# A change to a kernel

A Trainium2 kernel in raw Bass. Each change is traced through the code before it is run; then its result is given, and at the end why.

## The inputs

From the reference program:

~~~python
kernel_name = 'mk_vit_tower_cls_d2_tok_img768_r4_ea8677'
~~~

The reference program's inputs, by name, type and shape:

~~~text
x: float32 [32, 3, 96, 96]
cls_tok: float32 [1, 1, 192]
L0_tok_W: float32 [768, 192]
L0_tok_b: float32 [192]
L0_tok_positions: float32 [1, 192, 14, 14]
L0_tok_cls_embedding: float32 [1, 1, 192]
L0_attn_A_w1: float32 [192, 384]
L0_attn_A_b1: float32 [384]
L0_attn_A_w2: float32 [384, 16]
L0_attn_A_b2: float32 [16]
L0_attn_B_w1: float32 [192, 384]
L0_attn_B_b1: float32 [384]
L0_attn_B_w2: float32 [384, 16]
L0_attn_B_b2: float32 [16]
L0_attn_C_w1: float32 [192, 384]
L0_attn_C_b1: float32 [384]
L0_attn_C_w2: float32 [384, 16]
L0_attn_C_b2: float32 [16]
L0_attn_d_w1: float32 [192, 192]
L0_attn_d_b1: float32 [192]
L0_attn_d_w2: float32 [192, 192]
L0_attn_d_b2: float32 [192]
L0_attn_D_param: float32 [192]
L0_attn_log_dt: float32 [192]
L0_ffn_Wr: float32 [8, 192]
L0_ffn_Wi: float32 [8, 768, 192]
L0_ffn_bi: float32 [8, 768]
L0_ffn_Wo: float32 [8, 192, 768]
L0_ffn_bo: float32 [8, 192]
L1_attn_down_W: float32 [192, 96]
L1_attn_down_b: float32 [96]
L1_attn_up_W: float32 [96, 192]
L1_attn_up_b: float32 [192]
L1_attn_f_in_W: float32 [96, 384]
L1_attn_f_conv_w: float32 [192, 4]
L1_attn_f_conv_b: float32 [192]
L1_attn_f_xproj_W: float32 [192, 56]
L1_attn_f_dt_W: float32 [24, 192]
L1_attn_f_dt_b: float32 [192]
L1_attn_f_A_log: float32 [192, 16]
L1_attn_f_D: float32 [192]
L1_attn_f_out_W: float32 [192, 96]
L1_attn_f_ln_g: float32 [96]
L1_attn_f_ln_b: float32 [96]
L1_attn_b_in_W: float32 [96, 384]
L1_attn_b_conv_w: float32 [192, 4]
L1_attn_b_conv_b: float32 [192]
L1_attn_b_xproj_W: float32 [192, 56]
L1_attn_b_dt_W: float32 [24, 192]
L1_attn_b_dt_b: float32 [192]
L1_attn_b_A_log: float32 [192, 16]
L1_attn_b_D: float32 [192]
L1_attn_b_out_W: float32 [192, 96]
L1_attn_b_ln_g: float32 [96]
L1_attn_b_ln_b: float32 [96]
L1_ffn_router_w: float32 [8, 192]
L1_ffn_router_b: float32 [8]
L1_ffn_expert_w: float32 [8, 192, 192]
L1_ffn_expert_b: float32 [8, 192]
~~~

## The kernel

This version passes the check below. Parts that the changes do not touch are left out, as marked.

~~~python
import numpy as np
import concourse.bass as bass
from concourse import mybir
from contextlib import ExitStack
BATCH, SEQ, D = 32, 38, 192
GROUPS = 4
IMG = BATCH // GROUPS
T = IMG * SEQ
HALF = T // 2
GRID = 6
NP = GRID * GRID
KP, PDIM = 6, 128
DM, DR = 128, 64
PK = T + HALF
NSEQ = PK // SEQ
NS = 16
NC = 2
STEPS = NS // NC
FB = 128 // NS
QB = 2
# ... lines 21 to 27 stand in the diff
BN, RANK = 96, 24
TILES, TW = 3, 102
STARTS = (0, 101, 202)
EPS = 1e-5
A_MIN, A_MAX = 1e-13, 3e22
RESTART = 1e16
PAIRS = GROUPS * TILES * TW * 2
CAP_BLOCKS = -(-GROUPS * TILES * TW // 128)
BLOCKS = (PAIRS + EXPERTS * 127) // 128
assert BLOCKS % 3 == 0
SCATTERS = 16 * (2 * TILES + 1)
M_CHAIN = 17
NBLK = 128
def _layout(widths):
    at, out = 0, {}
    for name, width in widths:
        out[name] = (at, width)
        at += width
    return out, at
PAD = DM + DR + 2 * DR
W128A = [
    ("tok_W", KP * D), ("posm", NP), ("posr", NP), ("tok_b", 2), ("cls_m", 2), ("cls_r", 2),
    ("log_dt", 2), ("sign", 1), ("fAlog", FEAT_BLOCKS), ("bAlog", FEAT_BLOCKS),
    ("m1_w", 1344), ("m1_b", 11), ("m2_w0", 6 * NBLK), ("m2_w1", 3 * NBLK), ("m2_b", 2),
    ("d_b2", 2), ("D0", 2),
]
W128 = [
    ("ident", 128), ("gsum", 128 + MAIN_BLOCKS - 1), ("gsumr", 128 + DR + REST_BLOCKS - 1), ("d_w2", PAD), ("rank", EXPERTS),
    ("r_w", EXPERTS), ("eoff", EXPERTS), ("blk", CAP_BLOCKS), ("below", EXPERTS * EXPERTS), ("bid", BLOCKS), ("tri", TW),
    ("down", BN), ("down_b", 1), ("up", D), ("up_b", 2),
# ... lines 58 to 62 left out
W128 += [("er_w", EXPERTS), ("er_b", 1), ("ew", EXPERTS * D), ("eb", D)]
# ... lines 64 to 72 left out
    def __init__(self, sem, per_group, start=0):
        self.sem, self.per_group, self.start = sem, per_group, start
    def after(self, g, k):
        return g * self.per_group + (self.start + k)
def later(signal):
    return Signal(signal.sem, signal.per_group, GROUPS * signal.per_group)
class Stage:
    pass
def vit_tower(nc, x_p, c128a, c64a, c128, c64, sel_d, ex_m, ex_r, ex_b, out_m, out_r):
    fp32, bf16, i32, u32 = mybir.dt.float32, mybir.dt.bfloat16, mybir.dt.int32, mybir.dt.uint32
    ALU, ACT, AX = mybir.AluOpType, mybir.ActivationFunctionType, mybir.AxisListType
    with ExitStack() as ctx:
# ... lines 85 to 109 left out
        def cm(name, a=0, b=None, p=128, p0=0):
            buf, (at, width) = (CMA, ATA[name]) if name in ATA else (CM, AT[name])
            return buf[p0:p, at + a:at + (width if b is None else b)]
# ... lines 113 to 119 left out
        P, M, Q = Stage(), Stage(), Stage()
# ... lines 121 to 123 left out
        def residual_buffers(s, name):
            s.Hm, s.HrK = sb(name + "_Hm", [128, T]), sb(name + "_Hr", [128, T])
            s.Xm, s.XrK = sb(name + "_Xm", [128, T]), sb(name + "_Xr", [128, T])
            s.Hr, s.Xr = s.HrK[0:DR, :], s.XrK[0:DR, :]
# ... lines 128 to 167 left out
        Om = sb("Om", [128, T])
        Or = sb("Or", [DR, T])
        dAK, BBK = (sb(x, [128, SLOTS * QB * T]) for x in ("dA", "BB"))
# ... lines 171 to 184 left out
        dAq, BBq = (x[:, :].rearrange("p (a b t) -> p a b t", a=SLOTS, b=QB) for x in (dAK, BBK))
# ... lines 186 to 210 left out
        L.Hm, L.Hr, L.HrK, L.XrK, L.SQrK = P.Hm, P.Hr, P.HrK, M.XrK, P.SQrK
        HBm, HBr = HID[:, 0, :], HID[0:DR, 1, :]
        PS = ctx.enter_context(nc.psum_tensor("PS", [128, 8, 512], fp32))
# ... lines 214 to 221 left out
        h_md = nc.dram_tensor("h_md", [GROUPS, DM, T], fp32, kind="Internal").ap()
        h_rd = nc.dram_tensor("h_rd", [GROUPS, DR, T], fp32, kind="Internal").ap()
        keep_d = nc.dram_tensor("keep_d", [GROUPS, TW, TILES * (2 * EXPERTS + 4)], fp32, kind="Internal").ap()
# ... lines 225 to 234 left out
        stored, out_free = sig("stored", 32), sig("out_free", 1)
# ... lines 236 to 242 left out
        def gate_signals(s, n):
            s.logits_mm, s.logits_ready, s.logits_T = sig(n + "_logits_mm", 1), sig(n + "_logits_ready", 1), sig(n + "_logits_T", 1)
            s.gap_ready, s.ratio_ready = sig(n + "_gap_ready", 1), sig(n + "_ratio_ready", 1)
            s.acc_started, s.back_T = sig(n + "_acc_started", 1), sig(n + "_back_T", 1)
# ... lines 247 to 258 left out
        Q.gates_ready, Q.gates_T, Q.gates_T_ready, Q.bias_mm = (sig("q_" + x, 1) for x in ("gates_ready", "gates_T", "gates_T_ready", "bias_mm"))
        scan_signals(P, "p", 1)
        Q.w_ready = sig("q_w_ready", 2)
        rows_written = sig("rows_written", 2 * 96)
        landed = [sig(f"landed{i}", 2 * 32 * QSTEPS // SLOTS) for i in range(SLOTS)]
        b_times_w, decay_ready = sig("b_times_w", 2 * QSTEPS), sig("decay_ready", 2 * QSTEPS)
        q_scanned, q_product, q_summed = (sig(x, 2 * QSTEPS) for x in ("q_scanned", "q_product", "q_summed"))
        bc_mm, bc_copied, y_taken = sig("bc_mm", 4), sig("bc_copied", 4), sig("y_taken", 2)
        P.residual, M.residual, Q.residual = sig("p_residual", 1), sig("m_residual", 1), sig("q_residual", 1)
        P.chain, M.chain, Q.chain = sig("p_chain", 6), sig("m_chain", M_CHAIN), sig("q_chain", 19)
# ... lines 269 to 275 left out
        t_mm, xt_copied, wide_mm, gelu_ready = sig("t_mm", 1), sig("xt_copied", 1), sig("wide_mm", 2), sig("gelu_ready", 2)
        narrow_mm, y_copied = sig("narrow_mm", 1), sig("y_copied", 1)
        rows_ready, rows_chain, mixed = sig("rows_ready", 1), sig("rows_chain", 3), sig("mixed", TILES)
        final = Signal(sem("final"), 1, start=1)
        tok_mm = sig("tok_mm", 2)
        hid_mm, hid_ready = sig("hid_mm", 11), sig("hid_ready", 11)
        abs_ready = sig("abs_ready", 1)
        delta_mm, delta_ready, packed_x = sig("delta_mm", 1), sig("delta_ready", 1), sig("packed_x", 1)
        a_bc = sig("a_bc", STEPS)
        ap_ready, b_times_a = sig("ap_ready", STEPS), sig("b_times_a", STEPS)
        lin_mm, lin_acc = sig("lin_mm", TILES * EXPERTS // 2), sig("lin_acc", TILES * EXPERTS)
        shift_ready, shift_exp = sig("shift_ready", 1), sig("shift_exp", 1)
        bott_mm, bott_ready = sig("bott_mm", 1), sig("bott_ready", 1)
        in_mm, in_copied, conv_ready, u_ready = sig("in_mm", 2), sig("in_copied", 2), sig("conv_ready", 2), sig("u_ready", 2)
        dt24_mm, dt24_ready, dt_mm, dt_raw = sig("dt24_mm", 2), sig("dt24_ready", 2), sig("dt_mm", 2), sig("dt_raw", 2)
        abs_dt, exp_dt, log_dt_ready = sig("abs_dt", 2), sig("exp_dt", 2), sig("log_dt_ready", 2)
        y_gated, out_mm, out_copied = sig("y_gated", 2), sig("out_mm", 2), sig("out_copied", 2)
        bn_mean, bn_centred, bn_squares, bn_var = sig("bn_mean", 2), sig("bn_centred", 2), sig("bn_squares", 2), sig("bn_var", 2)
        bn_log, bn_rstd, bn_done = sig("bn_log", 2), sig("bn_rstd", 2), sig("bn_done", 2)
        y_sum, up_proj = sig("y_sum", 1), sig("up_proj", 1)
        block = ctx.enter_context(nc.Block())
        TURN_BANK, OUT_BANK, WIDE_BANK = 0, 1, 2
        HALF_FT = FT // 2
        def seqs(ap):
            return ap.rearrange("p (s t) -> p s t", t=SEQ)
        PARTS = [(slice(0, 128), slice(0, T), slice(0, T), slice(0, DM)),
                 (slice(0, DR), slice(T, PK), slice(0, HALF), slice(DM, D)),
                 (slice(DR, 128), slice(T, PK), slice(HALF, T), slice(DM, D))]
        MAIN_REST = (slice(0, T), slice(T, PK))
# ... lines 305 to 311 stand in the diff
        def over_blocks(eng, body):
            for p in range(3):
                body(0, p)
            with eng.Fori(1, BLOCKS // 3 - 1) as i:
                for p in range(3):
                    body(i, p)
            for p in range(3):
                body(BLOCKS // 3 - 1, p)
        def second_pass(eng, part_a, part_b):
# ... lines 321 to 327 stand in the diff
            part_b(GROUPS - 1, GROUPS - 2, None)
            part_a(None, GROUPS - 1)
            part_b(None, GROUPS - 1, None)
        def landings(k, c):
            return k * (QSTEPS // SLOTS) + c // SLOTS + 1
        def follower(i, p):
            return (i, p + 1) if p < 2 else (i + 1, 0)
        def previous(i, p):
            return (i, p - 1) if p else (i - 1, 2)
        def is_end(b):
            return isinstance(b, int) and b == BLOCKS - 1
        def early(b, n):
            return isinstance(b, int) and b < n
        def is_first(g):
            return isinstance(g, int) and g == 0
        def is_last(g):
            return isinstance(g, int) and g == GROUPS - 1
        @block.sync
        def _(sp):
            sp.dma_start(xp[:, :, :], x_p[0, :, :, :]).then_inc(s_x, 16)
            sp.dma_start(CMA, c128a[:, :]).then_inc(s_const[0], 16)
            sp.dma_start(CRA[0:DR, :], c64a[:, :]).then_inc(s_const[0], 16)
            for i in range(3):
                a, b = SEG128[i], SEG128[i + 1]
                sp.dma_start(CM[:, a:b], c128[:, a:b]).then_inc(s_const[i], 16)
                a, b = SEG64[i], SEG64[i + 1]
                sp.dma_start(CR[0:DR, a:b], c64[:, a:b]).then_inc(s_const[i], 16)
            sp.wait_ge(prep_pool, 2)
            zeros = slots_d.rearrange("(p j r) n -> p j (r n)", p=128, j=8)
            for j in range(8):
                sp.dma_start(zeros[:, j, :], ZERO).then_inc(s_zero, 16)
            def first(s, p, m):
                if m is not None:
                    sp.wait_ge(scan_out.sem, scan_out.after(m, 1))
                    sp.dma_start(h_md[bass.ds(m, 1), :, :].rearrange("g p t -> p (g t)"), M.Hm[:, :]).then_inc(h_stored.sem, 16)
                    sp.dma_start(h_rd[bass.ds(m, 1), :, :].rearrange("g p t -> p (g t)"), M.Hr[:, :]).then_inc(h_stored.sem, 16)
                if p is not None and not is_last(p):
                    sp.wait_ge(tok_mm.sem, tok_mm.after(p, 2))
# ... lines 366 to 372 stand in the diff
            first(None, None, GROUPS - 1)
            sp.wait_ge(table_ready, 1)
            sp.wait_ge(s_zero, 128)
            sp.wait_ge(scattered.sem, scattered.after(GROUPS, 0))
            def load_block(i, p):
                b = 3 * i + p
                place = sp.value_load(tab_rows[0:1, bass.ds(b, 1)], min_val=0, max_val=EXPERTS * CAP_BLOCKS - 1)
                expert = sp.value_load(tab_expert[0:1, bass.ds(b, 1)], min_val=0, max_val=EXPERTS - 1)
                if not early(b, 3):
                    sp.wait_ge(t_mm.sem, t_mm.after(b - 3, 1))
                sp.dma_start(XB[:, p, :], slots_d.rearrange("(a r) n -> a r n", r=128)[bass.ds(place, 1), :, :].rearrange("a r n -> r (a n)")).then_inc(s_block[p], 16)
                if not early(b, 3):
                    sp.wait_ge(narrow_mm.sem, narrow_mm.after(b - 3, 1))
                sp.dma_start(WX[:, p, :], ex_m[bass.ds(expert, 1), :, :].rearrange("e p n -> p (e n)")).then_inc(s_weights[p], 16)
                sp.dma_start(WXR[DR:128, p, :], ex_r[bass.ds(expert, 1), :, :].rearrange("e p n -> p (e n)")).then_inc(s_weights[p], 16)
                sp.dma_start(WXB[0:1, p, :], ex_b[bass.ds(expert, 1), :, :].rearrange("e p n -> p (e n)")).then_inc(s_weights[p], 16)
            over_blocks(sp, load_block)
            def load_keep(g):
                sp.dma_start(KEEP[:, :, :].rearrange("p t n -> p (t n)"), keep_d[bass.ds(g, 1), :, :].rearrange("g p n -> p (g n)")).then_inc(keep_loaded.sem, 16)
            def load_h(g):
                sp.dma_start(M.Hm[:, :], h_md[bass.ds(g, 1), :, :].rearrange("g p t -> p (g t)")).then_inc(h_loaded.sem, 16)
                sp.dma_start(M.Hr[:, :], h_rd[bass.ds(g, 1), :, :].rearrange("g p t -> p (g t)")).then_inc(h_loaded.sem, 16)
            load_keep(0)
            sp.wait_ge(h_stored.sem, h_stored.after(GROUPS, 0))
            load_h(0)
            def load_next(g):
                sp.wait_ge(mixed.sem, mixed.after(g, TILES))
                load_keep(g + 1)
                sp.wait_ge(M.residual.sem, M.residual.after(g, 1))
                load_h(g + 1)
            def store(g):
                sp.wait_ge(final.sem, final.after(g, 1))
                sp.dma_start(out_m[bass.ds(g, 1), :, :].rearrange("g p t -> p (g t)"), Om[:, :]).then_inc(stored.sem, 16)
                sp.dma_start(out_r[bass.ds(g, 1), :, :].rearrange("g p t -> p (g t)"), Or[:, :]).then_inc(stored.sem, 16)
            def store_end(g):
                sp.wait_ge(stored.sem, stored.after(g, 32))
                sp.sem_inc(out_free.sem, 1)
# ... lines 410 to 416 left out
            def read_rows(g, k, c):
                n, slot = k * QSTEPS + c, c % SLOTS
                if n >= SLOTS or not is_first(g):
                    sp.wait_ge(q_scanned.sem, q_scanned.after(g, n - SLOTS + 1))
# ... lines 421 to 428 left out
            for g in range(GROUPS):
                write_rows(g, 0)
                for c in range(QSTEPS):
# ... lines 432 to 437 left out
                for c in range(QSTEPS):
                    read_rows(g, 1, c)
                if g + 2 < GROUPS:
                    load_next(g + 1)
            for g in range(GROUPS - 2, GROUPS):
# ... lines 443 to 445 left out
        def _(pool):
            pool.sem_inc(out_free.sem, 1)
            nc.gpsimd.memset(ones_d[:, :], 1.0 / D)
            nc.gpsimd.memset(ones_bn[:, :], 1.0 / BN)
            pool.sem_inc(final.sem, 1)
# ... lines 451 to 511 left out
            def product_step(g, k, c):
                n = k * QSTEPS + c
# ... lines 514 to 520 left out
            def part_a(g, tail):
                if g is not None:
                    for c in range(QSTEPS):
                        product_step(g, 0, c)
                        h = HOOKS.get(c)
                        if not is_last(g):
# ... lines 527 to 531 left out
            def part_b(g, tail, nxt):
                if g is not None:
                    for c in range(QSTEPS):
# ... lines 535 to 537 left out
        def _(act):
# ... lines 539 to 591 left out
            def inputs(g, k):
                s = DIRS[k]
                act.wait_ge(conv_ready.sem, conv_ready.after(g, k + 1))
                nc.scalar.activation(s.UP[:, :], s.CV, ACT.Silu)
                nc.scalar.activation(s.URr[:, 0:HALF], s.CV[0:DR, T:PK], ACT.Silu)
                nc.scalar.activation(s.URr[:, HALF:T], s.CV[DR:128, T:PK], ACT.Silu).then_inc(u_ready.sem, 1)
            def projected(g, k):
                act.wait_ge(dt24_mm.sem, dt24_mm.after(g, k + 1))
                nc.scalar.activation(DT24, PS[0:RANK, Z_BANK[k], 0:T], ACT.Copy).then_inc(dt24_ready.sem, 1)
                act.wait_ge(bc_mm.sem, bc_mm.after(g, 2 * k + 1))
                nc.scalar.activation(DIRS[k].Bw, PS[:, X_BANK, 0:T], ACT.Copy).then_inc(bc_copied.sem, 1)
            def raw_steps(g, k):
                d = "fb"[k]
                act.wait_ge(bc_mm.sem, bc_mm.after(g, 2 * k + 2))
                nc.scalar.activation(DIRS[k].Cw, PS[:, X_BANK, 0:T], ACT.Copy).then_inc(bc_copied.sem, 1)
                act.wait_ge(dt_mm.sem, dt_mm.after(g, k + 1))
                for h, cols in enumerate(MAIN_REST):
                    last = nc.scalar.activation(DIRS[k].DL[:, cols], PS[:, Z_BANK[k], cols], ACT.Identity, bias=cm(d + "dtb", h, h + 1))
                last.then_inc(dt_raw.sem, 1)
            def softplus(g, k):
                s = DIRS[k]
                act.wait_ge(abs_dt.sem, abs_dt.after(g, k + 1))
                nc.scalar.activation(s.OM[:, :], s.TM[:, :], ACT.Exp, scale=-1.0).then_inc(exp_dt.sem, 1)
                act.wait_ge(exp_dt.sem, exp_dt.after(g, k + 1))
                nc.scalar.activation(LZ, s.OM[:, :], ACT.Ln, bias=1.0).then_inc(log_dt_ready.sem, 1)
            def q_decay(g, k, c):
                slot = c % SLOTS
                act.wait_ge(landed[slot].sem, landed[slot].after(g, 32 * landings(k, c)))
                for i in range(QB):
# ... lines 621 to 626 stand in the diff
                    act.wait_ge(b_times_a.sem, b_times_a.after(g, c - 1))
                    act.wait_ge(ap_ready.sem, ap_ready.after(g, c - 1))
                for h, cols in enumerate(MAIN_REST):
                    last = nc.scalar.activation(dA[:, c % 2, :, cols], PS[:, A_BANK:A_BANK + NC, cols], ACT.Exp,
                                                scale=neg_dt0[:, h:h + 1])
                last.then_inc(P.da_ready.sem, 1)
            def output(g, k):
                act.wait_ge(out_mm.sem, out_mm.after(g, k + 1))
                nc.scalar.activation(DIRS[k].YT, PS[0:BN, AFTER_BANK[k], 0:T], ACT.Copy).then_inc(out_copied.sem, 1)
            def output_rstd(g, k):
                act.wait_ge(bn_centred.sem, bn_centred.after(g, k + 1))
                nc.scalar.activation(Q.SQm[0:BN, :], Q.Cm[0:BN, :], ACT.Square).then_inc(bn_squares.sem, 1)
                act.wait_ge(bn_var.sem, bn_var.after(g, k + 1))
                power(Q, BN, PS[0:BN, AFTER_BANK[k], 0:T], bn_log, bn_rstd, g, k + 1)
            def first(s, p, m):
                if s is not None:
                    p_decay(s, 0)
                for c in range(STEPS):
                    if c == 2:
                        both_rstd(p, m)
                    if s is not None and c + 1 < STEPS:
                        p_decay(s, c + 1)
                    if c == 1:
                        if m is not None:
                            squares(M, m, 0)
                        if p is not None:
                            squares(P, p, 0)
                    if c == 3:
                        if m is not None:
# ... lines 656 to 678 left out
                        act.wait_ge(P.set_mm.sem, P.set_mm.after(p, 1))
                        nc.scalar.activation(P.V[:, :], PS[:, 7, 0:T], ACT.Identity, bias=cm("m2_b", 0, 1)).then_inc(P.set_copied.sem, 1)
                        hidden(p, 9, 11)
                if p is not None:
                    if s is not None:
                        act.wait_ge(P.c_bc.sem, P.c_bc.after(s, STEPS))
                    act.wait_ge(abs_ready.sem, abs_ready.after(p, 1))
                    nc.scalar.activation(P.S3[:, 0, :], P.V[:, :], ACT.Copy).then_inc(P.set_copied.sem, 1)
                    act.wait_ge(P.set_ready.sem, P.set_ready.after(p, 1))
                    copy_set(P, p, 1, 1, 4, cm("m2_b", 1, 2))
                    nc.scalar.activation(P.UP[:, 0:T], P.Xm[:, :], ACT.Copy)
                    nc.scalar.activation(P.UP[0:DR, T:PK], P.Xr[:, 0:HALF], ACT.Copy)
                    nc.scalar.activation(P.UP[DR:128, T:PK], P.Xr[:, HALF:T], ACT.Copy).then_inc(packed_x.sem, 1)
                    act.wait_ge(delta_mm.sem, delta_mm.after(p, 1))
                    if s is not None:
                        act.wait_ge(ap_ready.sem, ap_ready.after(s, STEPS))
                    nc.scalar.activation(P.DL[:, 0:T], PS[:, 7, 0:T], ACT.Sigmoid, bias=cm("d_b2", 0, 1))
                    nc.scalar.activation(P.DL[:, T:PK], PS[:, 7, T:PK], ACT.Sigmoid, bias=cm("d_b2", 1, 2)).then_inc(delta_ready.sem, 1)
            first_pass(act, first)
            def gelus(i, p):
                b = 3 * i + p
                if not early(b, 3):
                    act.wait_ge(narrow_mm.sem, narrow_mm.after(b - 3, 1))
                for h in range(2):
                    act.wait_ge(wide_mm.sem, wide_mm.after(b, h + 1))
                    for j in range(HALF_FT):
                        f = h * HALF_FT + j
                        last = nc.scalar.activation(HX[:, p, f, :], PS[:, WIDE_BANK + 2 * p + h, j * 128:(j + 1) * 128], ACT.Gelu,
                                                    bias=WX[:, p, FFN + FT * D + f:FFN + FT * D + f + 1])
# ... lines 708 to 719 stand in the diff
                        in_copies(g, 1)
                    if tail is not None:
                        if c == 0:
                            output(tail, 1)
                        if c == 1:
                            output_rstd(tail, 1)
                        if c == 4:
                            squares(Q, tail, 0)
                            rstd(Q, tail, 0, 5)
                        if c == 6:
                            logits(Q, tail, 5, cm("er_b", p=EXPERTS))
                        if c == 7:
                            ratio(Q, tail)
                            act.wait_ge(shift_ready.sem, shift_ready.after(tail, 1))
                            nc.scalar.activation(Q.gate[0:TW, 7], Q.gate[0:TW, 6], ACT.Exp).then_inc(shift_exp.sem, 1)
                    if g is not None:
                        if c == 1:
                            inputs(g, 1)
                        if c == 2:
                            projected(g, 1)
                        if c == 3:
                            raw_steps(g, 1)
# ... lines 742 to 754 stand in the diff
                            if tail is not None:
                                act.wait_ge(Q.residual.sem, Q.residual.after(tail, 1))
                            nc.scalar.activation(HBm, L.Hm[:, :], ACT.Copy)
                            nc.scalar.activation(HBr, L.Hr[:, :], ACT.Copy).then_inc(hb_copied.sem, 1)
                        if c == 1:
                            output_rstd(g, 0)
                    if nxt is not None:
                        if c == 2:
                            squares(L, nxt, 0)
                            rstd(L, nxt, 0, 5)
                        if c == 3:
                            act.wait_ge(bott_mm.sem, bott_mm.after(nxt, 1))
                            nc.scalar.activation(HB[:, :], PS[0:BN, 5, 0:T], ACT.Identity, bias=cm("down_b", p=BN)).then_inc(bott_ready.sem, 1)
                            in_copies(nxt, 0)
                        if c == 4:
                            inputs(nxt, 0)
                            projected(nxt, 0)
                        if c == 5:
                            raw_steps(nxt, 0)
                        if c == 6:
                            softplus(nxt, 0)
            act.wait_ge(s_const[2], 32)
            second_pass(act, part_a, part_b)
        @block.vector
        def _(dve):
            for part in (CRA[DR:128, :], CR[DR:128, :], P.HrK[DR:128, :], P.XrK[DR:128, :], P.SQrK[DR:128, :], HIDrK[DR:128, :],
                         M.HrK[DR:128, :], M.XrK[DR:128, :], Q.SQrK[DR:128, :], M.LWK[:, :], M.gateK[:, :], M.ACCK[:, :],
                         Q.HrK[DR:128, :], Q.XrK[DR:128, :], Q.LWK[:, :], Q.gateK[:, :], Q.ACCK[:, :],
                         XT[0:DR, :, 1, :], WXB[:, :, :], ones_row[:, :]):
# ... lines 784 to 798 left out
            def centre(s, src, g, li, bank):
                dve.wait_ge(s.ln_mean.sem, s.ln_mean.after(g, li + 1))
                nc.vector.tensor_tensor(s.Cm[:, :], src.Hm[:, :], PS[:, bank, 0:T], ALU.subtract).then_inc(s.ln_centred.sem, 1)
                nc.vector.tensor_tensor(s.Cr[:, :], src.Hr[:, :], PS[0:DR, bank, 0:T], ALU.subtract).then_inc(s.ln_centred.sem, 1)
# ... lines 803 to 871 left out
            def gates_rows(s, g, bank):
                dve.wait_ge(s.gates_T.sem, s.gates_T.after(g, 1))
                nc.vector.tensor_copy(s.LW, PS[0:EXPERTS, bank, 0:T]).then_inc(s.gates_T_ready.sem, 1)
            def start_sum(s, g, bank01, bank2):
                dve.wait_ge(s.bias_mm.sem, s.bias_mm.after(g, 1))
                nc.vector.tensor_copy(s.ACC[0:TW, 0:2, :], PS[0:TW, bank01, 0:2 * D].rearrange("p (t n) -> p t n", n=D))
                nc.vector.tensor_copy(s.ACC[0:TW, 2, :], PS[0:TW, bank2, 0:D]).then_inc(s.acc_started.sem, 1)
                dve.wait_ge(s.acc_started.sem, s.acc_started.after(g, 1))
# ... lines 880 to 899 left out
            def b_product(g, k, c):
                slot = c % SLOTS
# ... lines 902 to 906 left out
            def direction_step(g, k, c):
                n, slot, back = k * QSTEPS + c, c % SLOTS, k == 1
                if c == 0:
                    b_product(g, k, 0)
                if c + 1 < QSTEPS:
# ... lines 912 to 918 left out
            def tokens(g):
                for k in range(2):
                    Hs, rows, pos, cls, bank = ((P.Hm, 128, posb_m, "cls_m", 7), (P.Hr, DR, posb_r, "cls_r", 4))[k]
# ... lines 922 to 929 left out
            def first_scan_input(g):
# ... lines 931 to 936 left out
                for rows, cols, toks, feats in PARTS:
                    x, h, D0 = (P.Xm, P.Hm, cm("D0", 0, 1)) if feats.start == 0 else (P.Xr, P.Hr, cm("D0", 1, 2, p=DR))
# ... lines 939 to 941 left out
            def first_scan_output(g, before):
# ... lines 943 to 946 left out
                for rows, cols, toks, feats in PARTS:
                    h = M.Hm if feats.start == 0 else M.Hr
# ... lines 949 to 988 left out
            def gated_output(g, k):
                d, s = "fb"[k], DIRS[k]
                dve.wait_ge(q_summed.sem, q_summed.after(g, (k + 1) * QSTEPS))
# ... lines 992 to 1060 left out
            dve.wait_ge(slots_ready.sem, slots_ready.after(GROUPS, 0))
# ... lines 1062 to 1105 left out
                rows_links[0] += 1
                ins.then_inc(rows_chain.sem, 1)
                dve.wait_ge(rows_chain.sem, rows_chain.after(g, rows_links[0]))
            def find_rows(g):
                rows_links[0] = 0
                (L, q, oh1, oh2, L2, w), _ = gate_views(M)
                dve.wait_ge(keep_loaded.sem, keep_loaded.after(g, 16))
                db = delta.unsqueeze(1).broadcast_to([TW, TILES, EXPERTS])
                nc.vector.tensor_tensor(q, oh1, db, ALU.mult)
                rows_link(g, nc.vector.tensor_tensor(L, oh2, db, ALU.mult))
                nc.vector.tensor_reduce(L2[:, :, 0], q, AX.X, ALU.add)
                rows_link(g, nc.vector.tensor_reduce(L2[:, :, 1], L, AX.X, ALU.add))
                rows_link(g, nc.vector.tensor_tensor(w[:, :, 0:2], L2[:, :, 0:2], KEEP[:, :, 2 * EXPERTS + 2:2 * EXPERTS + 4], ALU.add))
                nc.vector.tensor_copy(slot_u[:, :, :], w[:, :, 0:2]).then_inc(rows_ready.sem, 1)
            find_rows(0)
            def combine(g):
                dve.wait_ge(gathered.sem, gathered.after(g, 16 * 2 * TILES))
                for t in range(TILES):
                    last = nc.vector.tensor_scalar(M.ACC[0:TW, t, :], GA[:, t, 0, :], KEEP[:, t, 2 * EXPERTS:2 * EXPERTS + 1], None, ALU.mult)
                last.then_inc(M.acc_started.sem, 1)
                dve.wait_ge(M.acc_started.sem, M.acc_started.after(g, 1))
                for t in range(TILES):
                    nc.vector.scalar_tensor_tensor(M.ACC[0:TW, t, :], GA[:, t, 1, :], KEEP[:, t, 2 * EXPERTS + 1:2 * EXPERTS + 2],
                                                   M.ACC[0:TW, t, :], ALU.mult, ALU.add).then_inc(mixed.sem, 1)
            def second_mixture(g, u):
                t, j = u // 4, u % 4
                dve.wait_ge(lin_mm.sem, lin_mm.after(g, u + 1))
                for e in (2 * j, 2 * j + 1):
                    nc.vector.scalar_tensor_tensor(Q.ACC[0:TW, t, :], PS[0:TW, (4, 7)[u % 2], (e % 2) * D:(e % 2 + 1) * D],
# ... lines 1135 to 1146 stand in the diff
                            output_centre(tail, 1)
                        if c == 2:
                            output_norm(tail, 1)
                            dve.wait_ge(bn_done.sem, bn_done.after(tail, 2))
                            nc.vector.tensor_tensor(YS[:, 0, :], YS[:, 0, :], YS[:, 1, :], ALU.add).then_inc(y_sum.sem, 1)
                        if c == 4:
                            centre(Q, Q, tail, 0, 5)
                        if c == 7:
                            links[Q] = 0
                            gates_top(Q, tail, 4)
                    if g is not None:
                        if c == 4:
                            size_of_steps(g, 1)
                        if c == 6:
                            steps(g, 1)
                        if c == 1:
                            if tail is not None:
                                dve.wait_ge(out_mm.sem, out_mm.after(tail, 2))
                            convolve(g, 1)
                        if c == 2 and not is_last(g):
                            find_rows(g + 1)
                    if tail is not None:
                        if c == 3:
                            dve.wait_ge(up_proj.sem, up_proj.after(tail, 1))
                            nc.vector.scalar_tensor_tensor(Q.Hm[:, :], PS[:, 5, 0:T], cm("up_b", 0, 1), HBm, ALU.add, ALU.add)
                            nc.vector.scalar_tensor_tensor(Q.Hr[:, :], PS[0:DR, 4, 0:T], cm("up_b", 1, 2, p=DR), HBr, ALU.add, ALU.add).then_inc(Q.residual.sem, 1)
                            dve.wait_ge(Q.residual.sem, Q.residual.after(tail, 1))
                        if c == 5:
                            scale(Q, tail, 0)
# ... lines 1176 to 1189 stand in the diff
                    if tail is not None and c == 0:
                        start_sum(Q, tail, 5, 4)
                    if nxt is not None:
                        if c == 0:
                            combine(nxt)
                        if c == 1:
                            dve.wait_ge(M.back_T.sem, M.back_T.after(nxt, 1))
                            dve.wait_ge(h_loaded.sem, h_loaded.after(nxt, 32))
                            if g is not None:
                                dve.wait_ge(hb_copied.sem, hb_copied.after(g, 1))
                            nc.vector.tensor_tensor(L.Hm[:, :], M.Hm[:, :], PS[:, 5, 0:T], ALU.add)
                            nc.vector.tensor_tensor(L.Hr[:, :], M.Hr[:, :], PS[0:DR, 6, 0:T], ALU.add).then_inc(M.residual.sem, 1)
                            dve.wait_ge(M.residual.sem, M.residual.after(nxt, 1))
                        if c == 2:
                            centre(L, L, nxt, 0, 5)
                        if c == 3:
                            scale(L, nxt, 0)
                        if c == 4:
                            if g is not None:
                                dve.wait_ge(out_mm.sem, out_mm.after(g, 1))
                            convolve(nxt, 0)
                        if c == 6:
                            size_of_steps(nxt, 0)
                        if c == 7:
                            steps(nxt, 0)
                    if g is not None:
                        if c == 1:
                            output_centre(g, 0)
                        if c == 2:
# ... lines 1219 to 1230 stand in the diff
            pe.wait_ge(prep_pool, 1)
            pe.wait_ge(blank, BLANKS + 1)
            pe.wait_ge(sel_ready, 2)
            def mm(out, lhsT, rhs, first, last):
                return nc.tensor.matmul(out, lhsT, rhs, start=first, stop=last)
            def both(out, s, wm, wr):
                mm(out, wm, s.Xm[:, :], True, False)
                return mm(out, wr, s.XrK[:, :], False, True)
            def mean(s, src, g, li, bank):
                mm(PS[:, bank, 0:T], ones_d[:, :], src.Hm[:, :], True, False)
                mm(PS[:, bank, 0:T], ones_d[:, :], src.HrK[:, :], False, True).then_inc(s.ln_mean.sem, 1)
            def variance(s, g, li, bank):
                pe.wait_ge(s.ln_squares.sem, s.ln_squares.after(g, 2 * li + 2))
                mm(PS[:, bank, 0:T], ones_d[:, :], s.SQm, True, False)
                mm(PS[:, bank, 0:T], ones_d[:, :], s.SQrK[:, :], False, True).then_inc(s.ln_var.sem, 1)
            def hidden(g, first, last):
                for j in range(first, last):
                    a, b = j * 128, j * 128 + 128
                    if HIDDEN_BEFORE[j] is not None:
                        pe.wait_ge(hid_ready.sem, hid_ready.after(g, HIDDEN_BEFORE[j] + 1))
                    wr = cr("m1_w", a, b)
                    both(PS[:, HIDDEN_BANKS[j], 0:T], P, cm("m1_w", a, b), wr).then_inc(hid_mm.sem, 1)
            def broadcast(s, bank, buf, state):
                for i in range(NC):
                    mm(PS[:, bank + i, 0:T], SEL[:, state + i:state + i + 1].broadcast_to([128, 128]), s.S3[:, buf, 0:T], True, True)
                for i in range(NC):
                    for rows, cols, toks, _ in PARTS[1:]:
                        last = mm(PS[rows, bank + i, cols], SEL[:, state + i:state + i + 1].broadcast_to([128, DR]), s.S3[:, buf, toks], True, True)
                return last
# ... lines 1260 to 1286 left out
            def biases(s, g, bank01, bank2, bias):
                pe.wait_ge(s.gates_T_ready.sem, s.gates_T_ready.after(g, 1))
                for t, a in enumerate(STARTS):
                    out = PS[0:TW, bank01, t * D:(t + 1) * D] if t < 2 else PS[0:TW, bank2, 0:D]
                    last = mm(out, s.LWK[:, a:a + TW], bias, True, True)
                last.then_inc(s.bias_mm.sem, 1)
            def back(s, g, bank_m, bank_r):
# ... lines 1294 to 1297 left out
                last.then_inc(s.back_T.sem, 1)
# ... lines 1299 to 1329 left out
            def sum_step(g, k, c):
                n = k * QSTEPS + c
# ... lines 1332 to 1503 left out
            def second_mixture(g, beside, u):
                t, j, bank = u // 4, u % 4, (4, 7)[u % 2]
                if u == 0:
                    pe.wait_ge(Q.acc_started.sem, Q.acc_started.after(g, 1))
                elif u == 1:
                    if beside is not None:
                        pe.wait_ge(bn_log.sem, bn_log.after(beside, 1))
                elif u >= 2:
# ... lines 1512 to 1515 left out
            def part_a(g, tail):
# ... lines 1517 to 1519 left out
                if tail is not None:
                    pe.wait_ge(final.sem, final.after(tail, 0))
                if g is not None:
                    project_half(1, 1).then_inc(in_mm.sem, 1)
                if tail is not None:
                    sum_step(tail, 1, QSTEPS - 1)
                for n in range(QSTEPS):
                    c = HOOKS.get(n)
                    if tail is not None:
                        if c == 0:
                            direction_out(tail, 1)
                        if c == 4:
                            variance(Q, tail, 0, 5)
                        if c == 6:
                            logits(Q, tail, 5, cm("er_w", 0, 128), cr("er_w", 0, 128))
                    if g is not None and c == 2:
                        project_states(g, 1)
                    if g is not None and n:
                        sum_step(g, 0, n - 1)
                    if tail is not None:
                        if c == 1:
                            direction_var(tail, 1)
                        if c == 2:
                            pe.wait_ge(y_sum.sem, y_sum.after(tail, 1))
                            mm(PS[:, 5, 0:T], cm("up", 0, DM, p=BN), YS[:, 0, :], True, True)
                            mm(PS[:, 4, 0:T], cm("up", DM, DM + 128, p=BN), YS[:, 0, :], True, True).then_inc(up_proj.sem, 1)
                        if c == 3:
                            pe.wait_ge(Q.residual.sem, Q.residual.after(tail, 1))
                            mean(Q, Q, tail, 0, 5)
                        if c == 6:
                            logits_T(Q, tail, 4)
                    if g is not None and c == 2:
                        project_steps(g, 1)
                if tail is not None:
                    gates_T(Q, tail, 5)
# ... lines 1555 to 1564 stand in the diff
                    if nxt is not None and c == 5:
                        project_steps(nxt, 0)
                    if tail is not None and c is not None and 2 <= c < STEPS - 1:
                        second_mixture(tail, g, 2 * c - 2)
                    if g is not None and n:
                        sum_step(g, 1, n - 1)
                    if g is not None and c == 1:
# ... lines 1572 to 1577 stand in the diff
                            pe.wait_ge(M.residual.sem, M.residual.after(nxt, 1))
                            mean(L, L, nxt, 0, 5)
                        if c == 2:
                            variance(L, nxt, 0, 5)
                        if c == 3:
                            pe.wait_ge(L.ln_x.sem, L.ln_x.after(nxt, 1))
                            both(PS[0:BN, 5, 0:T], L, cm("down"), cr("down")).then_inc(bott_mm.sem, 1)
                            pe.wait_ge(bott_ready.sem, bott_ready.after(nxt, 1))
                            if g is not None:
                                pe.wait_ge(bc_copied.sem, bc_copied.after(g, 4))
                            project_half(0, 0)
                            project_half(0, 1).then_inc(in_mm.sem, 1)
                    if tail is not None:
                        if c == 0:
                            second_mixture(tail, g, 0)
                        if c == 1:
                            second_mixture(tail, g, 1)
                        if c is not None and 2 <= c < STEPS - 1:
                            second_mixture(tail, g, 2 * c - 1)
                    if nxt is not None and c == 4:
                        project_states(nxt, 0)
                if tail is not None:
                    pe.wait_ge(lin_acc.sem, lin_acc.after(tail, TILES * EXPERTS))
                    back(Q, tail, 7, 4)
            second_pass(pe, part_a, part_b)
def _rows(a):
    a = np.asarray(a)
    return a.reshape(a.shape[0], -1)
def _main_rest(v):
    v = np.asarray(v).reshape(D, -1)
# ... lines 1608 to 1619 left out
def _arrays(inp):
    I = {k: np.asarray(v) for k, v in inp.items()}
    x = I["x"].reshape(GROUPS, IMG, 3, GRID, 16, GRID, 16).transpose(0, 2, 4, 6, 1, 3, 5)
    x_p = np.ascontiguousarray(x.reshape(GROUPS, KP, 128, IMG * NP).transpose(0, 2, 1, 3))
# ... lines 1624 to 1699 left out
        for h, tail in enumerate(("", "_r")):
# ... lines 1701 to 1714 left out
    put("eb", I["L1_ffn_expert_b"])
# ... lines 1716 to 1718 left out
def kernel(**inputs):
# ... lines 1720 to 1724 left out
    out_m = nc.dram_tensor("out_m", (GROUPS, DM, T), mybir.dt.float32, kind="ExternalOutput").ap()
    out_r = nc.dram_tensor("out_r", (GROUPS, DR, T), mybir.dt.float32, kind="ExternalOutput").ap()
    vit_tower(nc, *args, out_m, out_r)
    got = run_bass_kernel_spmd(nc, [arrays], core_ids=[0]).results[0]
    both = np.concatenate([got["out_m"], got["out_r"]], axis=1).reshape(GROUPS, D, IMG, SEQ)
    return np.ascontiguousarray(both.transpose(0, 2, 3, 1).reshape(BATCH, SEQ, D))
~~~

## The check

Each version is built for the chip and then run in the instruction-level simulator with its race detector on. The run must end, and the outputs must be finite and agree with the reference within bounds. A version can fail by a data race, a semaphore race, a deadlock, NaN or inf, wrong values, a read of memory that it has not written, or a refusal by the build. The simulator fills memory that was never written with NaN and refuses most reads of bytes that still belong to an earlier tile.

## Change 1, to the kernel above

~~~diff
--- before.py
+++ after.py
@@ -21,7 +21,7 @@
 MAIN_BLOCKS, FEAT_BLOCKS = DM // FB, D // FB
 REST_BLOCKS = FEAT_BLOCKS - MAIN_BLOCKS
 QSTEPS = FEAT_BLOCKS // QB
-SLOTS = 4
+SLOTS, AHEAD = 4, 2
 HOOKS = {0: 0, 1: 1, 2: 2, 3: 3, 5: 4, 6: 5, 7: 6, 8: 7}
 EXPERTS, FFN = 8, 768
 FT = FFN // 128
@@ -305,7 +305,7 @@
         def first_pass(eng, body):
             body(None, 0, None)
             body(0, 1, None)
-            with eng.Fori(1, GROUPS - 1) as i:
+            for i in range(1, GROUPS - 1):
                 body(i, i + 1, i - 1)
             body(GROUPS - 1, None, GROUPS - 2)
             body(None, None, GROUPS - 1)
@@ -321,7 +321,7 @@
             part_b(None, None, 0)
             part_a(0, None)
             part_b(0, None, 1)
-            with eng.Fori(1, GROUPS - 1) as g:
+            for g in range(1, GROUPS - 1):
                 part_a(g, g - 1)
                 part_b(g, g - 1, g + 1)
             part_a(GROUPS - 1, GROUPS - 2)
@@ -366,7 +366,7 @@
                     sp.dma_start(xp[:, :, :], x_p[bass.ds(p + 1, 1), :, :, :].rearrange("g p k t -> p (g k) t")).then_inc(s_x, 16)
             first(None, 0, None)
             first(0, 1, None)
-            with sp.Fori(1, GROUPS - 2) as i:
+            for i in range(1, GROUPS - 2):
                 first(i, i + 1, i - 1)
             first(GROUPS - 2, GROUPS - 1, GROUPS - 3)
             first(GROUPS - 1, None, GROUPS - 2)
@@ -621,6 +621,13 @@
                     j = k * FEAT_BLOCKS + c * QB + i
                     last = nc.scalar.activation(dAq[:, slot, i, :], dAq[:, slot, i, :], ACT.Exp, scale=negA[:, j:j + 1])
                 last.then_inc(decay_ready.sem, 1)
+            def decay_ahead(g, k, c):
+                if c < QSTEPS:
+                    q_decay(g, k, c)
+                elif k == 0:
+                    q_decay(g, 1, c - QSTEPS)
+                elif not is_last(g):
+                    q_decay(g + 1, 0, c - QSTEPS)
             def p_decay(g, c):
                 act.wait_ge(a_bc.sem, a_bc.after(g, c + 1))
                 if c >= 2:
@@ -708,12 +715,10 @@
                     last.then_inc(gelu_ready.sem, 1)
             over_blocks(act, gelus)
             def part_a(g, tail):
-                if g is not None:
-                    q_decay(g, 0, 0)
                 for n in range(QSTEPS):
                     c = HOOKS.get(n)
-                    if g is not None and n + 1 < QSTEPS:
-                        q_decay(g, 0, n + 1)
+                    if g is not None:
+                        decay_ahead(g, 0, n + AHEAD)
                     if g is not None and c == 0:
                         if tail is not None:
                             act.wait_ge(y_gated.sem, y_gated.after(tail, 2))
@@ -742,13 +747,13 @@
                         if c == 5:
                             softplus(g, 1)
             def part_b(g, tail, nxt):
-                if g is not None:
-                    q_decay(g, 1, 0)
                 for n in range(QSTEPS):
                     c = HOOKS.get(n)
                     if g is not None:
-                        if n + 1 < QSTEPS:
-                            q_decay(g, 1, n + 1)
+                        decay_ahead(g, 1, n + AHEAD)
+                    elif nxt is not None and n + AHEAD >= QSTEPS:
+                        q_decay(nxt, 0, n + AHEAD - QSTEPS)
+                    if g is not None:
                         if c == 0:
                             output(g, 0)
                             act.wait_ge(M.residual.sem, M.residual.after(g, 1))
@@ -1135,12 +1140,20 @@
                                                    Q.gate[0:TW, 5, t, e:e + 1], Q.ACC[0:TW, t, :],
                                                    ALU.mult, ALU.add).then_inc(lin_acc.sem, 1)
                     dve.wait_ge(lin_acc.sem, lin_acc.after(g, t * EXPERTS + e + 1))
+            def add_mixture(g):
+                dve.wait_ge(Q.back_T.sem, Q.back_T.after(g, 1))
+                dve.wait_ge(out_free.sem, out_free.after(g, 1))
+                nc.vector.tensor_tensor(Om[:, :], Q.Hm[:, :], PS[:, 7, 0:T], ALU.add)
+                nc.vector.tensor_tensor(Or[:, :], Q.Hr[:, :], PS[0:DR, 4, 0:T], ALU.add).then_inc(final.sem, 1)
+                dve.wait_ge(final.sem, final.after(g, 1))
             def part_a(g, tail):
                 for n in range(QSTEPS):
                     c = HOOKS.get(n)
                     if g is not None:
                         direction_step(g, 0, n)
                     if tail is not None and n == 0:
+                        if tail:
+                            add_mixture(tail - 1)
                         gated_output(tail, 1)
                     if tail is not None:
                         if c == 1:
@@ -1176,14 +1189,15 @@
                         if c == 7:
                             gates_weights(Q, tail)
                             assert links[Q] == Q.chain.per_group, ("Q", links[Q])
-                if tail is not None:
-                    gates_rows(Q, tail, 5)
             def part_b(g, tail, nxt):
                 for n in range(QSTEPS):
                     c = HOOKS.get(n)
                     if g is not None:
                         direction_step(g, 1, n)
-                        if n == 0:
+                    if n == 0:
+                        if tail is not None:
+                            gates_rows(Q, tail, 5)
+                        if g is not None:
                             gated_output(g, 0)
                     if tail is not None and c is not None and c >= 2:
                         second_mixture(tail, 2 * c - 4)
@@ -1219,12 +1233,8 @@
                             output_norm(g, 0)
                     if tail is not None and c is not None and c >= 2:
                         second_mixture(tail, 2 * c - 3)
-                if tail is not None:
-                    dve.wait_ge(Q.back_T.sem, Q.back_T.after(tail, 1))
-                    dve.wait_ge(out_free.sem, out_free.after(tail, 1))
-                    nc.vector.tensor_tensor(Om[:, :], Q.Hm[:, :], PS[:, 7, 0:T], ALU.add)
-                    nc.vector.tensor_tensor(Or[:, :], Q.Hr[:, :], PS[0:DR, 4, 0:T], ALU.add).then_inc(final.sem, 1)
-                    dve.wait_ge(final.sem, final.after(tail, 1))
+                if is_last(tail):
+                    add_mixture(tail)
             second_pass(dve, part_a, part_b)
         @block.tensor
         def _(pe):
@@ -1555,10 +1565,10 @@
             def part_b(g, tail, nxt):
                 if g is not None:
                     sum_step(g, 0, QSTEPS - 1)
-                if tail is not None:
-                    biases(Q, tail, 5, 4, cm("eb"))
                 for n in range(QSTEPS):
                     c = HOOKS.get(n)
+                    if tail is not None and c == 0:
+                        biases(Q, tail, 5, 4, cm("eb"))
                     if g is not None:
                         if c == 0:
                             direction_out(g, 0)
@@ -1572,6 +1582,8 @@
                         direction_var(g, 0)
                     if nxt is not None:
                         if c == 0:
+                            if tail is not None:
+                                pe.wait_ge(Q.acc_started.sem, Q.acc_started.after(tail, 1))
                             pe.wait_ge(mixed.sem, mixed.after(nxt, TILES))
                             back(M, nxt, 5, 6)
                         if c == 1:
~~~

### Trace

1. Hunks in order.
 - `SLOTS, AHEAD = 4, 2` adds a constant. QSTEPS = (192/8)/2 = 12.
 - `first_pass`, `second_pass` and the sync engine's first loop turn `Fori` into Python `range`.
 - ScalarE: `decay_ahead` is added. `q_decay` runs two steps ahead across direction and group ends (dAK slots, `landed`, `decay_ready`).
 - VectorE: `add_mixture` is taken out of `part_b` and called at n == 0 of the next `part_a`, or at the end for the last group (PSUM banks 7 and 4, Q.Hm/Q.Hr, Om/Or, `final`, `out_free`, `Q.back_T`).
 - VectorE: `gates_rows` moves from the end of `part_a` to n == 0 of `part_b` (bank 5, Q.LW, `gates_T_ready`).
 - TensorE: `biases` moves into the loop at c == 0 (banks 5, 4). A wait on `Q.acc_started` precedes `back(M, nxt, 5, 6)`.

2. Unrolling. GROUPS = 4, so `range(1, GROUPS - 1)` gives 1, 2, and the sync loop `range(1, 2)` gives 1: the same trips as the `Fori`. `after` is plain arithmetic on either kind of index. What changes is that `isinstance(g, int)` now holds: `is_last(2)` and `is_first(1)` are still false. In `first_pass`, i = 2 gives p = 3, for which `is_last(p)` becomes true. The printed use, `if p is not None and not is_last(p)`, is in the sync engine, whose own loop stops at p = 2 and then passes 3 as an int as before. Uses in omitted lines cannot be judged. `bass.ds` with ints already served `first(GROUPS - 2, ...)`.

3. Are decays emitted exactly once and in order? `part_b(None, None, 0)`: n = 10, 11 emit (0,0,0), (0,0,1). `part_a(0)`: n = 0..9 emit (0,0,2)..(0,0,11), and n = 10, 11 emit (0,1,0), (0,1,1). `part_b(0)`: n = 0..9 emit (0,1,2)..(0,1,11), and n = 10, 11 emit (1,0,0), (1,0,1). Group 3 in `part_b` stops at `elif not is_last(g)`. That is 24 per group, in order, so `decay_ready` counts stay right.

4. Is a slot overwritten too early? Decay n+2 works in place after `landed[slot].after(g, 32 * landings(k, c))`. For (g,1,0) that is 32·4 = 128 of 192 per group, slot 0. The DMA behind it was issued after `q_scanned.after(g, n - SLOTS + 1)`: at n = 12, nine scans, so the old tenant (0,8) is scanned. The wait, not the distance, protects the slot.

5. Can the longer lead deadlock? Decay n+2 needs scans through n−2. ScalarE in trip n would block if VectorE at trip n−3 or earlier needed a ScalarE hook of trip n. The printed hooks: `output_centre` at c = 1 follows `output` at c = 0; `output_norm` at 2 follows `output_rstd` at 1; `size_of_steps` at 4 follows `raw_steps` at 3; `steps` at 6 follows `softplus` at 5. In `part_b`, `convolve` at 4 follows `in_copies` at 3, and `steps(nxt, 0)` at 7 follows `softplus` at 6. No VectorE hook precedes its ScalarE source.

6. Cross-boundary decays: (nxt,0,0) at n = 10 needs rows from `steps(nxt, 0)` at n = 8, whose ScalarE input is at n = 7. The hooks end at n = 8, so these two decays sit after all hook work, practically where `part_a` began. Hence negA has at least its old predecessors: the first use still follows the whole hook work of `part_b(None, None, 0)`. The sync engine reaches `read_rows(nxt,0,0)` after `load_next`, whose `mixed` and `M.residual` come at c = 0 and 1. Closed.

7. Count of `add_mixture`. `part_a(1, 0)`: `if tail` is false. `part_a(2, 1)` adds 0; `part_a(3, 2)` adds 1; `part_a(None, 3)` adds 2; `part_b(None, 3, None)` adds 3. Four in all. `final` starts at 1 from `pool.sem_inc(final.sem, 1)`.

8. TensorE's `pe.wait_ge(final.sem, final.after(tail, 0))` needs tail + 1, so `add_mixture(tail - 1)`, now in the same `part_a`. Can it cycle? VectorE does `direction_step(g, 0, 0)`, then `add_mixture`, then `gated_output(tail, 1)`, which needs 24 sums. The last sum, `sum_step(tail, 1, QSTEPS - 1)`, follows TensorE's wait. The addition comes before `gated_output`, so that pair is free. `direction_step(g, 0, 0)` would cycle only if it needed that last sum. TensorE has already done sum 10 at n = 11 of `part_b`, enough for two buffers. The waits inside `direction_step` are left out, so the single-buffer case cannot be excluded.

9. Who touches banks 7 and 4 between `back(Q, tail, 7, 4)` and the late read? TensorE is held by the `final` wait before later writes. Anything in lines 1517–1519, ahead of that wait, already ran with no order against the addition in the old version, which only the same `final` wait released. Q.Hm is next overwritten by VectorE at c = 3, after `dve.wait_ge(final.sem, final.after(g, 1))`.

10. The sync engine's `store` waits for `final`, now later. The ending loop is `range(GROUPS - 2, GROUPS)`, which suggests groups 0 and 1 are stored inside loops 2 and 3. `add_mixture(0)` follows `direction_step(2, 0, 0)`, which needs at least slot 0 landed and may need slot 1 for the next `b_product`. A store ahead of those reads would hang. Lines 432–437, which would show it, are left out. `out_free` is consistent with that reading: `add_mixture(1)` wants 2, one from the pool and one from `store_end(0)`.

11. `gates_rows` at n == 0: TensorE finishes `gates_T(Q, tail, 5)`, then `sum_step(g, 0, 11)`, then `biases`, which waits `gates_T_ready` before writing bank 5. In program order `biases` has not moved: it is still first after that sum. VectorE order is `direction_step(g,1,0)`, `gates_rows`, `gated_output(g,0)`, `start_sum`; TensorE order is sum 11, `biases`, `direction_out(g, 0)`. Each wait points to something earlier on the other queue.

12. The added wait `Q.acc_started.after(tail, 1)` is met by `start_sum(Q, tail, 5, 4)`, which precedes `combine(nxt)` on VectorE. It orders the bank 5 read before `back(M, nxt, 5, 6)` writes, as `mixed` did transitively. It cannot hang, since `bias_mm` was issued earlier on TensorE. Operands are those of the moved instructions, so no new legality question arises.

13. Weighing: no fault is established. The riskiest access is the late read of banks 7 and 4, closed by TensorE's `final.after(tail, 0)` wait. The residual risk is a hang, through the unseen place of `store` or the unseen waits of `direction_step`. The forecast is a pass.

Verdict before the run: it passes the check (chance of passing: 80 in 100).

### Result

The version passed the check. It also gave the right result on a Trainium2 chip.

## Why change 1 passed

A near version deadlocked:

~~~text
DeadlockException: Deadlock detected!
simulate(): machine quiescent with 42 timeline(s) still parked — deadlock:
  core 0 I-5207: parked on SemWait { wait: SyncWait { sync_type: semaphore, id: 159, ant_name: Some("q_bias_mm"), wait_mode: sem_ge_imm, wait_value: Some(4), wait_reg: None }, receive_overhead_ns: 7 }
  core 0 I-7546: parked on SemWait { wait: SyncWait { sync_type: semaphore, id: 154, ant_name: Some("q_acc_started"), wait_mode: sem_ge_imm, wait_value: Some(4), wait_reg: None }, receive_overhead_ns: 29 }
[cut]
~~~

From that version to this one:

~~~diff
--- before.py
+++ after.py
@@ -1568,8 +1568,8 @@
                 for n in range(QSTEPS):
                     c = HOOKS.get(n)
+                    if tail is not None and c == 0:
+                        biases(Q, tail, 5, 4, cm("eb"))
                     if g is not None:
                         if c == 0:
-                            if tail is not None:
-                                biases(Q, tail, 5, 4, cm("eb"))
                             direction_out(g, 0)
                     if nxt is not None and c == 5:
~~~

A place where this change could have broken, as the near version did, is the final trip, `part_b(None, GROUPS - 1, None)`: g and nxt are None, and tail is 3. TensorE must still issue the biases there. The guard `if tail is not None and c == 0:` stands outside `if g is not None:`, and `HOOKS` maps n = 0 to c = 0, so `biases(Q, tail, 5, 4, cm("eb"))` runs once for each tail 0 to 3.

The near version nested the call under `if g is not None:`, so it ran only for tails 0, 1 and 2, and `bias_mm` stopped at 3. VectorE's `start_sum` waits for `s.bias_mm.after(g, 1)` = 4, which matches "q_bias_mm" with `wait_value: Some(4)` in I-5207. It therefore never increments `acc_started` a fourth time. TensorE's `second_mixture` at u == 0 waits for `Q.acc_started.after(g, 1)` = 4, which matches I-7546. The engines are likely VectorE and TensorE; the message does not name them.

The deciding rule comes from the code: the increments must reach the value waited for on every trip, boundary trips included.

For the late addition, TensorE's `final.after(tail, 0)` wait protects banks 7 and 4 from the TensorE writes queued after it; lines 1517–1519, ahead of it, are left out.

The trace in hindsight. The forecast was right. Steps 7 to 9 decided the moved addition: four calls and a `final` wait of tail + 1, both recounted. Step 11 placed `biases` correctly but traced only trips with g present; it did not run `part_b(None, 3, None)`, the trip on which the near version hung.

Step 6 is too wide: "The sync engine reaches `read_rows(nxt,0,0)` after `load_next`". `if g + 2 < GROUPS:` calls it only for g = 0 and 1, so it stands before groups 1 and 2, not before group 3.

The other counts hold. Steps 2, 8, 9 and 10 rested partly on left-out lines. The pass settles, for the simulator, the doubts in steps 8 and 10 about a hang; the separate chip run gave the right result.

To carry over. When a semaphore-producing call is moved into a software-pipelined loop whose body takes optional stages, run the last trip, where only the tail stage remains, and check that the call's guard names the stage it serves and not a neighbouring one.
